# A change to a kernel

A Trainium2 kernel in raw Bass. Each change is traced through the code before it is run; then its result is given, and at the end why.

## The inputs

The reference program's inputs, by name, type and shape:

~~~text
x: float32 [3125, 128]
src: int32 [53125]
dst: int32 [53125]
edge_attr_32: float32 [53125, 32]
L0_gnn_Wq: float32 [128, 128]
L0_gnn_bq: float32 [128]
L0_gnn_Wk: float32 [128, 128]
L0_gnn_bk: float32 [128]
L0_gnn_Wv: float32 [128, 128]
L0_gnn_bv: float32 [128]
L0_gnn_We: float32 [32, 8]
L0_gnn_be: float32 [8]
L0_gnn_Wo: float32 [128, 128]
L0_gnn_bo: float32 [128]
L1_gnn_W: float32 [128, 128]
L1_gnn_b: float32 [128]
~~~

## The kernel

This version passes the check below. Parts that the changes do not touch are left out, as marked.

~~~python
from contextlib import ExitStack
import numpy as np
import concourse.bass as bass
from concourse import mybir
F32 = mybir.dt.float32
BF16 = mybir.dt.bfloat16
F16 = mybir.dt.float16
I32 = mybir.dt.int32
ALU = mybir.AluOpType
ACT = mybir.ActivationFunctionType
AX_X = mybir.AxisListType.X
P = 128
N = 3125
NT = 25
NPAD = NT * P
E = 53125
T = 13
GE = P * T
GROUPS = -(-E // GE)
H = 8
DH = 16
D = 128
EF = 32
C = H * (DH + 1)
HT = H * T
BIG = -1.0e30
# ... lines 27 to 30 left out
PCH = 5
CH = [(0, 4), (4, 8), (8, 12), (12, 13)]
NCH = len(CH)
# ... lines 34 to 39 stand in the diff
        self.nc, self.eng, self.sem, self.base, self.k = nc, eng, sem, base, 0
    def mark(self, ins):
        self.k += 1
        ins.then_inc(self.sem, 1)
    def sync(self):
        self.eng.wait_ge(self.sem, self.base + self.k)
    def then(self, ins):
        self.mark(ins)
        self.eng.wait_ge(self.sem, self.base + self.k)
    def check(self, total):
        assert self.k == total, (self.k, total)
def wait_apart(eng, sem, value, passed):
    if not isinstance(value, int):
        value = eng.to_reg(value)
    eng.wait_ge(*passed)
    eng.wait_ge(sem, value)
NA = 11
# ... lines 57 to 67 left out
TILES = GROUPS * T
DQ = 104
# ... lines 70 to 75 left out
    def then(ins):
        link.mark(ins)
        if meanwhile:
            meanwhile()
        link.sync()
# ... lines 81 to 84 left out
        then(nc_v.scalar_tensor_tensor(out=t, in0=t, scalar=-0.5, in1=v, op0=ALU.mult, op1=ALU.mult))
        then(nc_v.scalar_tensor_tensor(out=y, in0=t, scalar=1.5, in1=y, op0=ALU.add, op1=ALU.mult))
def build(nc, x, src_t, dst_t, dst_before, dst_after, dst_first, dst_run, src_run, attr, wqkv, bqkv, we, be, wo, bo, w1t, b1,
          ident_in, iota_in, imj_in, out):
    q_tab = nc.dram_tensor("q_tab", (NPAD, D), F32, kind="Internal").ap()
    kv_tab = nc.dram_tensor("kv_tab", (NPAD, 2 * D), F32, kind="Internal").ap()
# ... lines 91 to 96 left out
    line_tab = nc.dram_tensor("line_tab", (2 * GROUPS, P), BF16, kind="Internal").ap()
    dloc_tab = nc.dram_tensor("dloc_tab", (TILES, P), BF16, kind="Internal").ap()
    with ExitStack() as ctx:
        def sb(name, shape, dt=F32):
            return ctx.enter_context(nc.sbuf_tensor(name, shape, dt))
        def pb(name, shape, dt=F32):
            return ctx.enter_context(nc.psum_tensor(name, shape, dt))
        def sem(name):
            return ctx.enter_context(nc.semaphore(name))
        ident = sb("ident", [P, P])
        iota = sb("iota", [P, P])
        imj = sb("imj", [P, P])
# ... lines 109 to 111 left out
        wqkv_s = sb("wqkv_s", [P, 3 * D])
        bqkv_s = sb("bqkv_s", [P, 3 * D])
        we4 = sb("we4", [P, 4 * H])
        be_r = sb("be_r", [1, T, H])
        be_s = sb("be_s", [1, H])
# ... lines 117 to 120 left out
        dst_i = sb("dst_i", [P, GROUPS, T], I32)
        src_i = sb("src_i", [P, GROUPS, T], I32)
        before_i = sb("before_i", [P, GROUPS], I32)
        after_i = sb("after_i", [P, GROUPS], I32)
        first_i = sb("first_i", [P, GROUPS], I32)
# ... lines 126 to 130 left out
        dloc = sb("dloc", [P, GROUPS, T])
# ... lines 132 to 135 left out
        fwd_mask = sb("fwd_mask", [P, GROUPS, T])
        bwd_mask = sb("bwd_mask", [P, GROUPS, T])
        part_reset = sb("part_reset", [P, 2, GROUPS])
        part_rows = sb("part_rows", [2 * GROUPS, P], BF16)
        line = sb("line", [H, 2 * GROUPS, P], BF16)
        dloc_rows = sb("dloc_rows", [DQ, TILES // DQ, P], BF16)
# ... lines 142 to 147 left out
        nloc = sb("nloc", [P, GROUPS, T])
        oh_lo = sb("oh_lo", [P, 2, LO, T], BF16)
        xt = sb("xt", [P, NT, D + 1])
        xn = sb("xn", [P, 4, D])
        hT = sb("hT", [P, 2, D])
# ... lines 153 to 158 stand in the diff
        idx = sb("idx", [P, 2, T], I32)
        attr_s = sb("attr_s", [P, 2, 4, P])
# ... lines 161 to 163 left out
        S = sb("S", [P, 2, T, P])
# ... lines 165 to 245 left out
        ps_q = [pb(f"ps_q{i}", [P, 512]) for i in range(2)]
        ps_s = [pb(f"ps_s{i}", [P, 512]) for i in range(2)]
        ps_b = pb("ps_b", [P, 512])
        ps_r = pb("ps_r", [P, 512])
        ps_c = pb("ps_c", [P, 512])
        ps_f = pb("ps_f", [P, 512])
        p_bias = ps_c[:, 384:384 + HT]
        p_v1 = ps_b[0:H, 128:256]
        p_c1 = ps_b[:, 256:256 + H]
        p_v2 = ps_b[0:H, 288:416]
        p_c2 = ps_b[:, 416:416 + H]
        p_rc = ps_c[:, 0:C + 1]
# ... lines 258 to 263 stand in the diff
        s_line = sem("s_line")
        s_pool0 = sem("s_pool0")
        s_dv0 = sem("s_dv0")
        s_reset = sem("s_reset")
        s_reset8 = sem("s_reset8")
        s_base = sem("s_base")
        s_dloc = sem("s_dloc")
        s_dlocT = sem("s_dlocT")
        s_dlocrow = sem("s_dlocrow")
        s_dloc_st = sem("s_dloc_st")
        s_dlocb = [sem(f"s_dlocb{i}") for i in range(2)]
        s_part = sem("s_part")
        s_partT = sem("s_partT")
        s_partrow = sem("s_partrow")
        s_ber = sem("s_ber")
        s_zero = sem("s_zero")
        s_xn = sem("s_xn")
        s_xnT = sem("s_xnT")
        s_hT = sem("s_hT")
# ... lines 283 to 288 stand in the diff
        s_idx = sem("s_idx")
        s_attr = [sem(f"s_attr{i}") for i in range(2)]
        s_qwin = [sem(f"s_qwin{i}") for i in range(2)]
        s_xwin = [sem(f"s_xwin{i}") for i in range(2)]
        s_kv = [[sem(f"s_kv{i}_{c}") for c in range(NCH)] for i in range(2)]
# ... lines 294 to 296 left out
        s_nloc = sem("s_nloc")
# ... lines 298 to 316 left out
        s_wv = sem("s_wv")
# ... lines 318 to 345 left out
        s_faultsT = sem("s_faultsT")
        s_orderly = sem("s_orderly")
        s_idx1 = sem("s_idx1")
# ... lines 349 to 354 left out
        s_g1 = [sem(f"s_g1{i}") for i in range(2)]
        s_S1 = sem("s_S1")
        s_agg1 = sem("s_agg1")
# ... lines 358 to 365 left out
        (s_e_blank, s_e_init, s_e_idx, s_e_attr, s_e_rep, s_e_repT, s_e_bias, s_e_sc, s_e_scT, s_e_z, s_e_exp, s_e_wv,
         s_e_sum, s_e_new, s_e_own) = (s_stp, s_st, s_qt, s_prod, s_bias, s_sc, s_v1, s_v1T, s_cf, s_cfT, s_v2, s_v2T,
                                       s_cb, s_cbT, s_dA)
        s_e_got = s_kv[0]
# ... lines 370 to 372 left out
        (s_e_blank1, s_e_init1, s_e_idx1, s_e_put1, s_e_rep1, s_e_repT1, s_e_same1, s_e_sum1, s_e_new1, s_e_own1) = (
            s_dfac, s_fac, s_facd, s_z, s_p, s_wv, s_agg, s_agg1, s_rc, s_R)
        s_e_got1 = s_g1
        (s_n_got1, s_n_z1, s_n_ss1, s_n_norm1, s_n_th1, s_n_y1, s_n_put1, s_n_own1) = (
            s_xw1[0], s_zz1, s_ss1, s_norm1, s_th1, s_y1, s_yst, s_d1)
# ... lines 378 to 383 stand in the diff
        def h1_of(i):
            bank = [ps_q[0], ps_q[1], ps_s[0], ps_s[1], ps_b, ps_r, turned[1]][i // 4]
            return bank[:, i % 4 * D:(i % 4 + 1) * D]
        def known(g):
            return isinstance(g, int)
        def orderly(eng, passed):
            wait_apart(eng, s_orderly, 1, passed)
            return eng.to_reg(eng.value_load(orderly_i[0:1, 0:1], min_val=0, max_val=1))
        @block.sync
        def _(sp):
# ... lines 394 to 406 stand in the diff
                             (bo_s[:], bo), (w1_s[:], w1t), (b1_s[:], b1.partition_broadcast(P))):
                sp.dma_start(dst, src).then_inc(s_in, 16)
            sp.wait_ge(s_pool0, 1)
# ... lines 410 to 428 stand in the diff
                                     min_val=0, max_val=N - P)
            def load_dloc(g, b):
                if not (known(g) and g < 2):
                    wait_apart(sp, s_st, g - 1, (s_base, 1))
                sp.dma_start(dloc_b[:, b, :], dloc_tab.rearrange("(g t) p -> g (t p)", t=T)[bass.ds(g, 1), :]
                             .partition_broadcast(P)).then_inc(s_dlocb[b], 16)
# ... lines 435 to 455 left out
                sp.dma_start(x2_tab[bass.ds(w, P), :], x2[:, b, :]).then_inc(s_x2st, 16)
            in_order = orderly(sp, (s_base, 1))
# ... lines 458 to 465 stand in the diff
                sp.wait_ge(s_zero, 1)
# ... lines 467 to 483 left out
                store_nodes(GROUPS - 1, 1)
# ... lines 485 to 490 stand in the diff
                sp.dma_start(od_tab.rearrange("(p n) o -> p (n o)", n=NT), od_t[:]).then_inc(s_e_init, 16)
                with sp.Fori(0, TILES) as k:
                    wait_apart(sp, s_e_idx, 2 * k + 2, (s_base, 1))
                    sp.dma_start(e_attr, attr.rearrange("g (t e) p -> (g t) e p", e=EF)[bass.ds(k, 1)]
                                 .rearrange("o e p -> e (o p)")).then_inc(s_e_attr, 16)
                sp.wait_ge(s_e_put[0], 16 * TILES)
                sp.wait_ge(s_e_put[1], 16 * TILES)
# ... lines 498 to 504 left out
            for c in range(NT // PCH):
                rows = slice(PCH * c, PCH * c + PCH)
                sp.dma_start(xt[:, rows, :], node_rows(x2_tab)[:, rows, :]).then_inc(s_x2l[c], 16)
            sp.wait_ge(s_dinv, 1)
            sp.dma_start(dinv_tab.rearrange("(p n) o -> p (n o)", n=NT), dinv_t[:]).then_inc(s_dvst, 16)
            for c in range(NT // PCH):
                rows = slice(PCH * c, PCH * c + PCH)
                sp.wait_ge(s_hs, PCH * (c + 1))
                sp.dma_start(node_rows(hs_tab)[:, rows, :], hs_t[:, rows, :]).then_inc(s_hsst, 16)
# ... lines 514 to 536 left out
            with sp.Else():
# ... lines 538 to 540 left out
                sp.wait_ge(s_e_put1, 16 * TILES)
                def node_tile(n, rows=P):
# ... lines 543 to 546 left out
                    sp.dma_start(out[bass.ds(n * P, rows), :], y_out[0:rows, 0, :]).then_inc(s_n_put1, 16)
# ... lines 548 to 550 left out
                node_tile(NT - 1, N - (NT - 1) * P)
# ... lines 552 to 598 stand in the diff
            with pool.If_eq(in_order, 1):
# ... lines 600 to 603 left out
                    gather1(2 * m + 1, 1)
# ... lines 605 to 615 stand in the diff
        def _(dve):
# ... lines 617 to 622 left out
            pre.mark(V.memset(c1[:], BIG))
            pre.mark(V.memset(c2[:], BIG))
# ... lines 625 to 629 left out
            def stats(st, arrived):
                for c in range(NT // PCH):
                    dve.wait_ge(arrived[c], 16)
                    for i in range(PCH * c, PCH * c + PCH):
                        st.mark(V.bn_stats(st6[:, i, :], xt[:, i, 0:D]))
                    if c:
                        for i in range(PCH * (c - 1), PCH * c):
                            st.mark(V.bn_aggr(mv[:, i, :], st6[:, i, :]))
                    st.sync()
# ... lines 639 to 664 stand in the diff
            GT3 = [P, GROUPS, T]
            c0, c1_, c2_, c3 = 0, GROUPS * (T - 1), GROUPS * T, 2 * GROUPS * T
            c4, c5 = c3 + GROUPS + 2, c3 + GROUPS + 2 + DG * T
            def structure(i):
                pre.sync()
                if i == 2:
                    pre.mark(V.tensor_copy(first_f[:], first_i[:]))
# ... lines 672 to 692 left out
                if i == 9:
                    dve.wait_ge(s_dloc, 1)
                    pre.mark(V.scalar_tensor_tensor(out=checks[:, c2_:c3].rearrange("p (g t) -> p g t", g=GROUPS),
                                                    in0=dloc[:], scalar=float(P - 1), in1=fwd_mask[:], op0=ALU.is_gt,
                                                    op1=ALU.mult))
                if i == 10:
# ... lines 699 to 702 left out
                    pre.mark(V.tensor_scalar(checks[:, c3 + GROUPS + 1:c4], base_f[:, GROUPS - 1:], float(N - P), None,
# ... lines 704 to 731 stand in the diff
                return tile[:, g:g + 1] if known(g) else tile[:, bass.ds(g, 1)]
            def col3(tile, g):
                return (tile[:, g:g + 1, :] if known(g) else tile[:, bass.ds(g, 1), :]).rearrange("p g t -> p (g t)")
            def shift_matrix(g, b, used, ready):
                if not (known(g) and g < 2):
                    dve.wait_ge(used, g - 1)
                V.tensor_scalar(shift[:, b, :], imj[:], col(delta, g), None, ALU.is_equal).then_inc(ready, 1)
            def edge_one_hots(g, b, ready, t0):
                V.tensor_tensor(S[:, b, t0:T, :], col3(dloc, g)[:, t0:T].unsqueeze(2).to_broadcast([P, T - t0, P]),
                                iota[:].unsqueeze(1).to_broadcast([P, T - t0, P]), ALU.is_equal).then_inc(ready, 1)
            def row_one_hots(g, b):
# ... lines 743 to 745 left out
                V.tensor_scalar(ST[:, b].rearrange("p t e -> p (t e)"), dloc_b[:, b, :], imj[:, 0:1], None, ALU.is_equal)\
# ... lines 747 to 755 stand in the diff
            pre.then(V.tensor_copy(hi_f[:], part_i))
# ... lines 757 to 764 stand in the diff
                for i in parts:
                    oh, part, m = ((oh_hi, hi_f, HI), (oh_lo, lo_f, LO))[i]
                    V.tensor_tensor(oh[:, b], col3(part, g).unsqueeze(1).to_broadcast([P, m, T]),
                                    rep_hi[:, 0:m, :], ALU.is_equal).then_inc(s_oh, 1)
            def add_counts(g):
# ... lines 770 to 772 left out
                V.tensor_tensor(od_s[:], od_s[:], ps_f[0:HI, 3 * D:3 * D + LO], ALU.add).then_inc(s_od, 1)
# ... lines 774 to 781 left out
            def scores(g, b, st, more):
                def product(c):
                    t0, t1 = CH[c]
                    w = t1 - t0
                    dve.wait_ge(s_kv[b][c], 16 * w * ((g - b) // 2 + 1) if known(g) else (g + (2 - b)) * (8 * w))
# ... lines 787 to 789 left out
                    V.tensor_tensor(prod[:, c % 2, 0:w, :], kv[:, b, t0:t1, 0:D],
                                    ps_q[c % 2][:, 0:w * D].rearrange("p (t d) -> p t d", d=D), ALU.mult).then_inc(s_prod, 1)
                def per_head(c):
                    t0, t1 = CH[c]
# ... lines 794 to 806 left out
                V.tensor_tensor(sc[:], sc[:], p_bias.rearrange("p (t h) -> p h t", h=H), ALU.add).then_inc(s_sc, 1)
# ... lines 808 to 813 stand in the diff
                    source_one_hots(g + 1, 1 - b, (1,))
# ... lines 815 to 821 left out
            def backward(g, b, st):
# ... lines 823 to 825 left out
                V.tensor_tensor_scan(out=flat(bx)[:, ::-1], data0=reset8(bwd_reset8, g), data1=flat(f2)[:, ::-1],
                                     initial=BIG, op0=ALU.add, op1=ALU.max).then_inc(s_v2, 1)
# ... lines 828 to 831 left out
            def scan_partitions_back(g, b, st):
                dve.wait_ge(s_v2T, g + 1)
                V.tensor_tensor_scan(out=c2[:, 0:P][:, ::-1], data0=lines(g + GROUPS), data1=p_v2[:, ::-1],
                                     initial=BIG, op0=ALU.add, op1=ALU.max).then_inc(s_cb, 1)
# ... lines 836 to 838 left out
            def shifted(g, b, st):
# ... lines 840 to 842 left out
                V.tensor_tensor(z[:], sc[:], tmp8[:], ALU.subtract).then_inc(s_z, 1)
# ... lines 844 to 882 left out
            def step(g, b, edges=True, nodes=True, more=True, far=True):
                A = Steps(nc, dve, s_dA, NA * g)
# ... lines 885 to 961 left out
            def node_tile(n):
# ... lines 963 to 967 left out
                V.tensor_tensor(agn[:].rearrange("p (h d) -> p h d", h=H), old3[:, :, 0:DH],
                                rden[:].unsqueeze(2).to_broadcast([P, H, DH]), ALU.mult).then_inc(s_n_agn, 1)
                dve.wait_ge(s_n_o, n + 1)
                V.tensor_tensor(x2[:, 0, 0:D], ps_f[:, D:2 * D], e_kv[:, 0:D], ALU.add).then_inc(s_n_x2, 1)
                V.tensor_copy(x2[:, 0, D:D + 1], e_old[:, H + C:SC]).then_inc(s_n_x2, 1)
                st.check(NN)
            def edge_tile1(k):
# ... lines 975 to 977 left out
                V.tensor_scalar(same_dst, ps_s[0][:, 0:P], e_ids[:, 0:1], None, ALU.is_equal).then_inc(s_e_same1, 1)
# ... lines 979 to 981 left out
                V.tensor_tensor(e_new[:, 0:D], e_old[:, 0:D], ps_r[:, 0:D], ALU.add).then_inc(s_e_new1, 1)
                dve.wait_ge(s_e_put1, 16 * k + 16)
            def node_tile1(n):
# ... lines 985 to 993 left out
                st.then(V.tensor_scalar(a_, y_, 1e15, th[:], ALU.min, ALU.mult))
# ... lines 995 to 1001 stand in the diff
                step(1, 1)
# ... lines 1003 to 1005 left out
                step(GROUPS - 2, 0, far=False)
# ... lines 1007 to 1012 stand in the diff
                V.memset(e_new[:, 0:H], BIG).then_inc(s_e_blank, 1)
                V.memset(od_t[:], 0.0).then_inc(s_e_blank, 1)
                dve.wait_ge(s_e_init, 16 * (NT + 1))
                with dve.Fori(0, TILES) as k:
# ... lines 1017 to 1020 left out
            set_idx(1, 0, s_idx1)
            set_idx(3, 1, s_idx1)
# ... lines 1023 to 1122 left out
            def pair(n, j, more=True, far=True):
                out_rows(2 * n, 0, more=more)
                if far:
                    dve.wait_ge(s_g1[j], 8 * T * (n + 2 - j))
# ... lines 1127 to 1142 left out
            with dve.Else():
                V.memset(e_new, 0.0).then_inc(s_e_blank1, 1)
                dve.wait_ge(s_e_init1, 16 * NT)
                with dve.Fori(0, TILES) as k:
                    edge_tile1(k)
                with dve.Fori(0, NT) as n:
                    node_tile1(n)
# ... lines 1150 to 1165 stand in the diff
                for c in chunks:
                    t0, t1 = CH[c]
                    for t in range(t0, t1):
                        A.activation(S[:, b, t, :], iota[:], ACT.Abs, bias=nloc[:, g, t:t + 1] if known(g) else
                                     nloc[:, bass.ds(g, 1), t:t + 1].rearrange("p g t -> p (g t)")).then_inc(s_Sab, 1)
                    act.wait_ge(s_Sab, TA * g + t1)
                    A.activation(S[:, b, t0:t1, :], S[:, b, t0:t1, :], ACT.Relu, bias=1.0, scale=-1.0).then_inc(s_Sa, 1)
            def agg_copy(g):
# ... lines 1174 to 1176 left out
                A.copy(agT[:], ps_f[:, 0:D]).then_inc(s_agT, 1)
            def carry_factor(g):
                act.wait_ge(s_dfac, g + 1)
                A.activation(fac[:], dfac[:], ACT.Exp).then_inc(s_fac, 1)
            def weights(g):
# ... lines 1182 to 1184 left out
                A.activation(wv[:, :, 0:C].rearrange("p t (h e) -> p h t e", e=DH + 1)[:, :, :, DH], z[:], ACT.Exp)\
                    .then_inc(s_p, 1)
            def step(g, b, nodes=True, more=True):
                if more:
                    one_hots(g + 1, 1 - b, (0, 1))
                carry_factor(g)
                weights(g)
                if nodes:
# ... lines 1193 to 1204 stand in the diff
                with act.Fori(0, GROUPS // 2 - 1) as n:
                    step(2 * n + 1, 1)
# ... lines 1207 to 1209 left out
            with act.Else():
                with act.Fori(0, TILES) as k:
                    wait_apart(act, s_e_z, 2 * k + 2, (s_reset, 2))
                    A.activation(e_exp[:], e_exp[:], ACT.Exp).then_inc(s_e_exp, 1)
                with act.Fori(0, NT) as n:
                    wait_apart(act, s_n_agTp, n + 1, (s_reset, 2))
                    A.copy(agT[:], ps_f[:, 0:D]).then_inc(s_n_agT, 1)
            for i in range(NT):
# ... lines 1218 to 1220 left out
                A.activation(hT[:, i % 2, :], turned[i % 2][:, 0:D], ACT.Relu).then_inc(s_h2T, 1)
                if i == 0:
                    act.wait_ge(s_dinv, 1)
                A.activation(b1d[:, i, :], b1_s[:], ACT.Copy, scale=dinv_t[:, i:i + 1]).then_inc(s_b1d, 1)
            act.wait_ge(s_nc, 1)
            A.activation(lnv[:], rat[:], ACT.Ln, bias=1.0).then_inc(s_ln, 1)
            def norm_part(g):
                act.wait_ge(s_norm1, g + 1)
                A.activation(th[:], nrm[:], ACT.Tanh).then_inc(s_th1, 1)
            def one_hots1(n, j):
                if not (known(n) and n < 2):
                    act.wait_ge(s_agg1, 2 * n - 2)
# ... lines 1233 to 1239 left out
            def count_copies(n, banks):
                if 0 in banks and not (known(n) and n == 0):
                    act.wait_ge(s_agg1, 2 * n - 1)
# ... lines 1243 to 1264 left out
            with act.Else():
                with act.Fori(0, NT) as n:
                    wait_apart(act, s_n_z1, n + 1, (s_reset, 2))
                    A.activation(hsq[:, 0, :], agn[:], ACT.Square, accum_out=ss[:]).then_inc(s_n_ss1, 1)
                    wait_apart(act, s_n_norm1, n + 1, (s_reset, 2))
                    A.activation(th[:], nrm[:], ACT.Tanh).then_inc(s_n_th1, 1)
# ... lines 1271 to 1277 stand in the diff
                    pe.wait_ge(s_hT, i - 1)
                M.transpose(ps_s[i % 2][:, 0:D], xn[:, i % 4, :], ident[:]).then_inc(s_xnT, 1)
            turn_tile(0)
            for i in range(NT):
# ... lines 1282 to 1300 stand in the diff
                    if not (known(g) and g == 0):
                        pe.wait_ge(s_sc, g)
                    M.matmul(p_bias, ones_row[:], be_r[:].rearrange("p t h -> p (t h)"), start=True, stop=False)
                    pe.wait_ge(s_attr[b], 32 * ((g - b) // 2 + 1) if known(g) else (g + (2 - b)) * 16)
                for k in parts:
                    r, w = (P, 4 * H) if k < 3 else (EF, H)
                    mm = M.matmul(p_bias[:, 4 * H * k:4 * H * k + w], attr_s[0:r, b, k, :], we4[0:r, 0:w],
# ... lines 1308 to 1310 left out
            def query(g, b, chunks):
                if 0 in chunks:
                    pe.wait_ge(s_qwin[b], 16 * ((g - b) // 2 + 1) if known(g) else (g + (2 - b)) * 8)
                for c in chunks:
                    t0, t1 = CH[c]
# ... lines 1316 to 1323 left out
            def turned_front(g):
                pe.wait_ge(s_v1, g + 1)
                M.transpose(p_v1, f1[:, :, T - 1], ident[:]).then_inc(s_v1T, 1)
            def window_sums(g, b, edges=True):
                pe.wait_ge(s_wv, 2 * g + 1)
# ... lines 1329 to 1344 left out
            def step(g, b, edges=True, nodes=True, more=True):
# ... lines 1346 to 1351 left out
                if edges:
                    wait_apart(pe, s_cf, g + 1, (s_part, 1))
                    M.transpose(p_c1, c1[:, b, 0:P], ident[0:H, 0:H]).then_inc(s_cfT, 1)
# ... lines 1355 to 1362 left out
                    M.transpose(p_v2, bx[:, :, 0], ident[:]).then_inc(s_v2T, 1)
                    wait_apart(pe, s_cb, g + 1, (s_part, 1))
                    M.transpose(p_c2, c2[:, 1:P + 1], ident[0:H, 0:H]).then_inc(s_cbT, 1)
                if edges and more:
                    query(g + 1, 1 - b, (0,))
                if nodes:
                    pe.wait_ge(s_agn, g)
                    M.transpose(ps_f[:, 0:D], agn[:], ident[:]).then_inc(s_agTp, 1)
                if edges and more:
                    bias(g + 1, 1 - b, (0, 1))
                    query(g + 1, 1 - b, (1,))
                if nodes:
                    pe.wait_ge(s_agT, g)
                    if not (known(g) and g == 1):
                        pe.wait_ge(s_x2, 2 * g - 2)
                    M.matmul(ps_f[:, D:2 * D], ones_row[:], bo_s[:], start=True, stop=False)
# ... lines 1379 to 1384 stand in the diff
            with pe.If_eq(in_order, 1):
                bias(0, 0, (0, 1, 2, 3))
# ... lines 1387 to 1395 left out
            with pe.Else():
                past = (s_part, 1)
                with pe.Fori(0, TILES) as k:
                    wait_apart(pe, s_e_rep, 2 * k + 2, past)
                    M.transpose(ps_s[0][:, 0:P], dst_rep, ident[:])
                    M.transpose(ps_s[0][:, P:2 * P], src_rep, ident[:]).then_inc(s_e_repT, 1)
                    wait_apart(pe, s_e_attr, 16 * k + 16, past)
                    M.matmul(ps_b[:, 0:H], ones_row[:], be_s[:], start=True, stop=False)
                    M.matmul(ps_b[:, 0:H], e_attr, we4[0:EF, 0:H], start=False, stop=True).then_inc(s_e_bias, 1)
# ... lines 1405 to 1410 left out
                    M.matmul(ps_r[:, C + 1:C + 2], same_src, e_wv[:, C:C + 1], start=True, stop=True).then_inc(s_e_sum, 1)
                with pe.Fori(0, NT) as n:
                    wait_apart(pe, s_n_agn, n + 1, past)
                    M.transpose(ps_f[:, 0:D], agn[:], ident[:]).then_inc(s_n_agTp, 1)
# ... lines 1415 to 1483 left out
def kernel(**inputs):
# ... lines 1485 to 1487 left out
    def filled(v, rows, value=0):
# ... lines 1489 to 1495 left out
    src = filled(a["src"], GROUPS * GE, N)
    dst = filled(a["dst"], GROUPS * GE, N)
    runs = dst.reshape(GROUPS * P, T)
    before = np.concatenate([np.full(1, -1, np.int32), runs[:-1, T - 1]]).reshape(GROUPS, P).T
    after = np.concatenate([runs[1:, 0], np.full(1, -1, np.int32)]).reshape(GROUPS, P).T
    attr = filled(a["edge_attr_32"], GROUPS * GE).reshape(GROUPS, P, T * EF).transpose(0, 2, 1)
    rows, cols = np.indices((P, P)).astype(np.float32)
# ... lines 1503 to 1526 left out
~~~

## The check

Each version is built for the chip and then run in the instruction-level simulator with its race detector on. The run must end, and the outputs must be finite and agree with the reference within bounds. A version can fail by a data race, a semaphore race, a deadlock, NaN or inf, wrong values, a read of memory that it has not written, or a refusal by the build. The simulator fills memory that was never written with NaN and refuses most reads of bytes that still belong to an earlier tile.

## Change 1, to the kernel above

~~~diff
--- before.py
+++ after.py
@@ -34,6 +34,7 @@
 TA = CH[2][1]
 HALF = 7
 TB = CH[2][0]
+LASTCUT = 3
 TV = T - 2
 class Steps:
     def __init__(self, nc, eng, sem, base):
@@ -153,6 +154,7 @@
         st6 = sb("st6", [P, NT, 6])
         mv = sb("mv", [P, NT, 2])
         ve = sb("ve", [P, NT])
+        neg_mean = sb("neg_mean", [P, NT])
         rs_a = sb("rs_a", [P, NT])
         rs_t = sb("rs_t", [P, NT])
         qkv = sb("qkv", [P, 2, PCH, 3 * D])
@@ -258,6 +260,9 @@
         p_fb = ps_c[:, 256:256 + H]
         s_in = sem("s_in")
         s_w = sem("s_w")
+        s_id = sem("s_id")
+        s_wq = sem("s_wq")
+        s_mean = sem("s_mean")
         s_xin = [sem(f"s_xin{i}") for i in range(NT // PCH)]
         s_od_st = sem("s_od_st")
         s_line_st = sem("s_line_st")
@@ -283,6 +288,7 @@
         s_qkvp = sem("s_qkvp")
         s_qkv = sem("s_qkv")
         s_tab = [sem(f"s_tab{i}") for i in range(2)]
+        s_kvt = [sem(f"s_kvt{i}") for i in range(2)]
         s_oh = sem("s_oh")
         s_hist = sem("s_hist")
         s_od = sem("s_od")
@@ -378,6 +384,7 @@
         block = ctx.enter_context(nc.Block())
         def node_rows(tab):
             return tab.rearrange("(p n) d -> p n d", n=NT)
+        qkv_banks = [ps_q[0], ps_q[1], ps_r, ps_c]
         sum_banks = [ps_r, ps_f]
         count_banks = [ps_q[0], ps_q[1], ps_s[0], ps_s[1], ps_b, ps_c]
         turned = [ps_f, ps_c]
@@ -394,13 +401,16 @@
             for c in range(NT // PCH):
                 rows = slice(PCH * c, PCH * c + PCH)
                 sp.dma_start(xt[:, rows, 0:D], node_rows(x)[:, rows, :]).then_inc(s_xin[c], 16)
-            for dst, src in ((wqkv_s[:], wqkv), (bqkv_s[:], bqkv.partition_broadcast(P)), (ident[:], ident_in)):
-                sp.dma_start(dst, src).then_inc(s_w, 16)
-            for dst, src in ((iota[:], iota_in), (imj[:], imj_in),
+                if c == 0:
+                    sp.dma_start(ident[:], ident_in).then_inc(s_id, 16)
+                if c == 2:
+                    sp.dma_start(wqkv_s[:], wqkv).then_inc(s_w, 16)
+            sp.dma_start(bqkv_s[:], bqkv.partition_broadcast(P)).then_inc(s_w, 16)
+            for dst, src in ((first_i[:], dst_first.partition_broadcast(P)),
                              (dst_i[:].rearrange("p g t -> p (g t)"), dst_t),
                              (src_i[:].rearrange("p g t -> p (g t)"), src_t),
                              (before_i[:], dst_before), (after_i[:], dst_after),
-                             (first_i[:], dst_first.partition_broadcast(P)),
+                             (iota[:], iota_in), (imj[:], imj_in),
                              (dst_run_i, dst_run.rearrange("p (g t) -> p g t", g=DG)),
                              (src_run_i[:].rearrange("p g t -> p (g t)"), src_run),
                              (be_s[:], be), (wo_s[:], wo),
@@ -410,19 +420,20 @@
             for k in range(4):
                 sp.dma_start(we4[EF * k:EF * k + EF, H * k:H * k + H], we).then_inc(s_in, 16)
             for c in range(NT // PCH):
+                rows = slice(PCH * c, PCH * c + PCH)
+                if c == NT // PCH - 1:
+                    sp.wait_ge(s_qkv, PCH * c + LASTCUT)
+                    sp.dma_start(node_rows(kv_tab)[:, PCH * c:PCH * c + LASTCUT, :], qkv[:, c % 2, 0:LASTCUT, D:3 * D])\
+                        .then_inc(s_kvt[c % 2], 16)
                 sp.wait_ge(s_qkv, PCH * (c + 1))
-                rows = slice(PCH * c, PCH * c + PCH)
+                cut = rows.start + (LASTCUT if c == NT // PCH - 1 else 0)
+                sp.dma_start(node_rows(kv_tab)[:, cut:rows.stop, :], qkv[:, c % 2, cut - rows.start:, D:3 * D])\
+                    .then_inc(s_kvt[c % 2], 16)
                 sp.dma_start(node_rows(q_tab)[:, rows, :], qkv[:, c % 2, :, 0:D]).then_inc(s_tab[c % 2], 16)
-                sp.dma_start(node_rows(kv_tab)[:, rows, :], qkv[:, c % 2, :, D:3 * D]).then_inc(s_tab[c % 2], 16)
-            sp.wait_ge(s_partrow, 2)
-            sp.dma_start(line_tab, part_rows[:]).then_inc(s_line_st, 16)
-            sp.wait_ge(s_line_st, 16)
-            sp.dma_start(line[:], line_tab.partition_broadcast(H)).then_inc(s_line, 16)
-            sp.wait_ge(s_dlocrow, 1)
-            sp.dma_start(dloc_tab.rearrange("(c q) p -> q c p", q=DQ), dloc_rows[:]).then_inc(s_dloc_st, 16)
+                if c == 2:
+                    sp.wait_ge(s_dlocrow, 1)
+                    sp.dma_start(dloc_tab.rearrange("(c q) p -> q c p", q=DQ), dloc_rows[:]).then_inc(s_dloc_st, 16)
             sp.wait_ge(s_base, 1)
-            sp.wait_ge(s_tab[0], 32 * 3)
-            sp.wait_ge(s_tab[1], 32 * 2)
             sp.wait_ge(s_dloc_st, 16)
             def base_of(g):
                 return sp.value_load(base_i[0:1, g:g + 1] if known(g) else base_i[0:1, bass.ds(g, 1)],
@@ -458,8 +469,14 @@
             with sp.If_eq(in_order, 1):
                 load_dloc(0, 0)
                 load_dloc(1, 1)
+                sp.wait_ge(s_partrow, 2)
+                sp.dma_start(line_tab, part_rows[:]).then_inc(s_line_st, 16)
+                sp.wait_ge(s_tab[0], 16 * 3)
+                sp.wait_ge(s_tab[1], 16 * 2)
                 load_edges(0, 0)
                 load_edges(1, 1)
+                sp.wait_ge(s_line_st, 16)
+                sp.dma_start(line[:], line_tab.partition_broadcast(H)).then_inc(s_line, 16)
                 load_dloc(2, 0)
                 load_nodes(0, 0)
                 load_nodes(1, 1)
@@ -485,6 +502,9 @@
                 sp.wait_ge(s_x2st, 16 * GROUPS)
                 sp.wait_ge(s_pad, 16)
             with sp.Else():
+                sp.wait_ge(s_tab[0], 16 * 3)
+                sp.wait_ge(s_tab[1], 16 * 2)
+                sp.wait_ge(s_partrow, 2)
                 sp.wait_ge(s_e_blank, 3)
                 for i in range(NT):
                     sp.dma_start(state_tab[P * i:P * i + P, :], e_new).then_inc(s_e_init, 16)
@@ -552,47 +572,53 @@
         @block.gpsimd
         def _(pool):
             nc.gpsimd.memset(we4[:], 0.0).then_inc(s_pool0, 1)
-            pool.wait_ge(s_tab[0], 32 * 3)
-            pool.wait_ge(s_tab[1], 32 * 2)
+            pool.wait_ge(s_pool0, 1)
+            def tables():
+                pool.wait_ge(s_kvt[0], 16 * 4)
+                pool.wait_ge(s_kvt[1], 16 * 2)
             def at(j):
                 return bass.IndirectOffsetOnAxis(ap=e_idx[:, j:j + 1], axis=0)
             def gather(g, b):
-                wait_apart(pool, s_idx, g + 1, (s_tab[0], 32 * 3))
+                wait_apart(pool, s_idx, g + 1, (s_pool0, 1))
                 for c, (t0, t1) in enumerate(CH):
                     if c in (0, 2) and not (known(g) and g < 2):
-                        wait_apart(pool, s_wv, 2 * g - 3 + c // 2, (s_tab[0], 32 * 3))
+                        wait_apart(pool, s_wv, 2 * g - 3 + c // 2, (s_pool0, 1))
                     for t in range(t0, t1):
                         if t == HALF:
-                            wait_apart(pool, s_kv[b][c], 32 * (g - b) + 16 * (t - t0), (s_tab[0], 32 * 3))
+                            wait_apart(pool, s_kv[b][c], 32 * (g - b) + 16 * (t - t0), (s_pool0, 1))
                         pool.indirect_dma_start(out=kv[:, b, t, :], out_offset=None, in_=kv_tab,
                                                 in_offset=bass.IndirectOffsetOnAxis(ap=idx[:, b, t:t + 1], axis=0))\
                             .then_inc(s_kv[b][c], 16)
-            in_order = orderly(pool, (s_tab[0], 32 * 3))
+            in_order = orderly(pool, (s_pool0, 1))
             with pool.If_eq(in_order, 1):
+                tables()
                 gather(0, 0)
                 gather(1, 1)
                 with pool.Fori(1, GROUPS // 2) as n:
                     gather(2 * n, 0)
                     gather(2 * n + 1, 1)
             with pool.Else():
+                tables()
+                pool.wait_ge(s_tab[0], 16 * 3)
+                pool.wait_ge(s_tab[1], 16 * 2)
                 pool.wait_ge(s_e_init, 16 * (NT + 1))
                 with pool.Fori(0, TILES) as k:
-                    wait_apart(pool, s_e_idx, 2 * k + 2, (s_tab[0], 32 * 3))
+                    wait_apart(pool, s_e_idx, 2 * k + 2, (s_pool0, 1))
                     for i, (rows, tab, j) in enumerate(((e_query, q_tab, 0), (e_kv, kv_tab, 1), (e_old, state_tab, 0),
                                                         (e_od[:, 0:1], od_tab, 1))):
                         pool.indirect_dma_start(out=rows, out_offset=None, in_=tab, in_offset=at(j)).then_inc(s_e_got[i], 16)
-                    wait_apart(pool, s_e_new, k + 1, (s_tab[0], 32 * 3))
+                    wait_apart(pool, s_e_new, k + 1, (s_pool0, 1))
                     pool.indirect_dma_start(out=state_tab, out_offset=at(0), in_=e_new, in_offset=None).then_inc(s_e_put[0], 16)
                     pool.indirect_dma_start(out=od_tab, out_offset=at(1), in_=e_od[:, 1:2], in_offset=None)\
                         .then_inc(s_e_put[1], 16)
             pool.wait_ge(s_hsst, 16 * (NT // PCH))
             def gather1(n, j):
-                wait_apart(pool, s_idx1, n + 1, (s_tab[0], 32 * 3))
+                wait_apart(pool, s_idx1, n + 1, (s_pool0, 1))
                 if not (known(n) and n < 2):
-                    wait_apart(pool, s_agg1, 2 * n - 2, (s_tab[0], 32 * 3))
+                    wait_apart(pool, s_agg1, 2 * n - 2, (s_pool0, 1))
                 for t in range(T):
                     if t == HALF:
-                        wait_apart(pool, s_g1[j], 8 * T * (n - j) + 16 * t, (s_tab[0], 32 * 3))
+                        wait_apart(pool, s_g1[j], 8 * T * (n - j) + 16 * t, (s_pool0, 1))
                     pool.indirect_dma_start(out=kv[:, j, t, 0:D], out_offset=None, in_=hs_tab,
                                             in_offset=bass.IndirectOffsetOnAxis(ap=idx[:, j, t:t + 1], axis=0))\
                         .then_inc(s_g1[j], 16)
@@ -605,11 +631,11 @@
             with pool.Else():
                 pool.wait_ge(s_e_init1, 16 * NT)
                 with pool.Fori(0, TILES) as k:
-                    wait_apart(pool, s_e_idx1, 2 * k + 2, (s_tab[0], 32 * 3))
+                    wait_apart(pool, s_e_idx1, 2 * k + 2, (s_pool0, 1))
                     pool.indirect_dma_start(out=e_kv[:, 0:D], out_offset=None, in_=hs_tab, in_offset=at(1)).then_inc(s_e_got1[0], 16)
                     pool.indirect_dma_start(out=e_old[:, 0:D], out_offset=None, in_=sum_tab, in_offset=at(0))\
                         .then_inc(s_e_got1[1], 16)
-                    wait_apart(pool, s_e_new1, k + 1, (s_tab[0], 32 * 3))
+                    wait_apart(pool, s_e_new1, k + 1, (s_pool0, 1))
                     pool.indirect_dma_start(out=sum_tab, out_offset=at(0), in_=e_new[:, 0:D], in_offset=None)\
                         .then_inc(s_e_put1, 16)
         @block.vector
@@ -639,26 +665,32 @@
                 for i in range(NT - PCH, NT):
                     st.mark(V.bn_aggr(mv[:, i, :], st6[:, i, :]))
                 st.sync()
-            stats(pre, s_xin)
+            for c in range(NT // PCH):
+                dve.wait_ge(s_xin[c], 16)
+                for i in range(PCH * c, PCH * c + PCH):
+                    pre.mark(V.bn_stats(st6[:, i, :], xt[:, i, 0:D]))
+                pre.sync()
+                for i in range(PCH * c, PCH * c + PCH):
+                    pre.mark(V.bn_aggr(mv[:, i, :], st6[:, i, :]))
+                pre.sync()
+                V.tensor_scalar(neg_mean[:, PCH * c:PCH * c + PCH], mv[:, PCH * c:PCH * c + PCH, 0], -1.0, None, ALU.mult)\
+                    .then_inc(s_mean, 1)
+                if c == 2:
+                    dve.wait_ge(s_w, 16 * 2)
+                    V.tensor_scalar(wqkv_s[:, 0:D], wqkv_s[:, 0:D], DH ** -0.5, None, ALU.mult).then_inc(s_wq, 1)
+                    pre.mark(V.tensor_scalar(bqkv_s[:, 0:D], bqkv_s[:, 0:D], DH ** -0.5, None, ALU.mult))
             pre.then(V.tensor_scalar(ve[:], mv[:, :, 1], EPS_LN, None, ALU.add))
             rsqrt(pre, rs_a[:], ve[:], rs_t[:])
-            dve.wait_ge(s_w, 16 * 3)
-            pre.mark(V.tensor_scalar(wqkv_s[:, 0:D], wqkv_s[:, 0:D], DH ** -0.5, None, ALU.mult))
-            pre.then(V.tensor_scalar(bqkv_s[:, 0:D], bqkv_s[:, 0:D], DH ** -0.5, None, ALU.mult))
-            def norm_tile(i):
-                if i >= 4:
-                    dve.wait_ge(s_xnT, i - 3)
-                V.tensor_scalar(xn[:, i % 4, :], xt[:, i, 0:D], mv[:, i, 0:1], rs_a[:, i:i + 1],
-                                ALU.subtract, ALU.mult).then_inc(s_xn, 1)
             def qkv_tile(i):
                 c = i // PCH
                 dve.wait_ge(s_qkvp, i + 1)
                 if i % PCH == 0 and c >= 2:
-                    dve.wait_ge(s_tab[c % 2], 32 * (c // 2))
-                V.tensor_tensor(qkv[:, c % 2, i % PCH, :], ps_q[i % 2][:, 0:3 * D], bqkv_s[:],
-                                ALU.add).then_inc(s_qkv, 1)
-            for i in range(3):
-                norm_tile(i)
+                    dve.wait_ge(s_tab[c % 2], 16 * (c // 2))
+                    dve.wait_ge(s_kvt[c % 2], 16 * (c // 2))
+                V.scalar_tensor_tensor(out=qkv[:, c % 2, i % PCH, :], in0=qkv_banks[i % 4][:, 0:3 * D], scalar=rs_a[:, i:i + 1],
+                                       in1=bqkv_s[:], op0=ALU.mult, op1=ALU.add).then_inc(s_qkv, 1)
+            qkv_tile(0)
+            qkv_tile(1)
             dve.wait_ge(s_in, 16 * 18)
             set_idx(0, 0, s_idx)
             set_idx(1, 1, s_idx)
@@ -704,28 +736,34 @@
                                              ALU.is_lt))
                 if i == 11:
                     V.tensor_reduce(faults[:], checks, AX_X, ALU.add).then_inc(s_faults, 1)
+                if i == 12:
+                    pre.mark(V.tensor_tensor(part_reset[:, 0, :], dst_i[:, :, T - 1], before_i[:], ALU.not_equal))
+                    pre.mark(V.tensor_tensor(part_reset[:, 1, :], dst_i[:, :, 0], after_i[:], ALU.not_equal))
+                if i == 13:
+                    V.tensor_scalar(part_reset[:], part_reset[:], BIG, None, ALU.mult).then_inc(s_part, 1)
                 if i == 20:
                     dve.wait_ge(s_faultsT, 1)
                     pre.then(V.tensor_reduce(faults_row[:, 0:1], ps_b[0:1, 0:P], AX_X, ALU.add))
                     V.tensor_scalar(orderly_i[:], faults_row[:, 0:1], 0.5, None, ALU.is_lt).then_inc(s_orderly, 1)
             for i in range(NT):
-                if i + 3 < NT:
-                    norm_tile(i + 3)
-                qkv_tile(i)
+                if i >= 2:
+                    qkv_tile(i)
                 structure(i)
             pre.mark(V.tensor_tensor(ofirst[:], first_f[:], base_f[:], ALU.subtract))
-            pre.mark(V.tensor_tensor(part_reset[:, 0, :], dst_i[:, :, T - 1], before_i[:], ALU.not_equal))
-            pre.mark(V.tensor_tensor(part_reset[:, 1, :], dst_i[:, :, 0], after_i[:], ALU.not_equal))
             pre.mark(V.tensor_tensor(fwd_reset[:, :, 1:], dst_i[:, :, 1:], dst_i[:, :, :-1], ALU.not_equal))
             pre.mark(V.memset(fwd_reset[:, :, 0:1], 1.0))
             pre.mark(V.tensor_tensor(bwd_reset[:, :, :-1], dst_i[:, :, 1:], dst_i[:, :, :-1], ALU.not_equal))
             pre.mark(V.memset(bwd_reset[:, :, T - 1:T], 1.0))
-            pre.mark(V.tensor_tensor(fwd_mask[:], dst_i[:], before_i[:].unsqueeze(2).to_broadcast(GT3), ALU.not_equal))
-            pre.then(V.tensor_tensor(bwd_mask[:], dst_i[:], after_i[:].unsqueeze(2).to_broadcast(GT3), ALU.not_equal))
-            V.tensor_scalar(nloc[:], dloc[:], -1.0, None, ALU.mult).then_inc(s_nloc, 1)
-            V.tensor_scalar(part_reset[:], part_reset[:], BIG, None, ALU.mult).then_inc(s_part, 1)
+            pre.sync()
             V.tensor_scalar(fwd_reset[:], fwd_reset[:], BIG, None, ALU.mult).then_inc(s_reset, 1)
             V.tensor_scalar(bwd_reset[:], bwd_reset[:], BIG, None, ALU.mult).then_inc(s_reset, 1)
+            dve.wait_ge(s_partT, 1)
+            V.tensor_copy(part_rows[0:GROUPS, :], ps_b[0:GROUPS, 0:P]).then_inc(s_partrow, 1)
+            V.tensor_copy(part_rows[GROUPS:, :], ps_b[GROUPS:2 * GROUPS, 0:P][:, ::-1]).then_inc(s_partrow, 1)
+            pre.mark(V.tensor_tensor(fwd_mask[:], dst_i[:], before_i[:].unsqueeze(2).to_broadcast(GT3), ALU.not_equal))
+            pre.mark(V.tensor_tensor(bwd_mask[:], dst_i[:], after_i[:].unsqueeze(2).to_broadcast(GT3), ALU.not_equal))
+            V.tensor_scalar(nloc[:], dloc[:], -1.0, None, ALU.mult).then_inc(s_nloc, 1)
+            pre.sync()
             pre.mark(V.tensor_scalar(fwd_mask[:], fwd_mask[:], BIG, None, ALU.mult))
             pre.then(V.tensor_scalar(bwd_mask[:], bwd_mask[:], BIG, None, ALU.mult))
             def col(tile, g):
@@ -747,9 +785,6 @@
                     .then_inc(s_st, 1)
             shift_matrix(0, 0, None, s_S)
             edge_one_hots(0, 0, s_S, TA)
-            dve.wait_ge(s_partT, 1)
-            V.tensor_copy(part_rows[0:GROUPS, :], ps_b[0:GROUPS, 0:P]).then_inc(s_partrow, 1)
-            V.tensor_copy(part_rows[GROUPS:, :], ps_b[GROUPS:2 * GROUPS, 0:P][:, ::-1]).then_inc(s_partrow, 1)
             pre.mark(V.tensor_copy(iota_b[:], iota[:]))
             pre.mark(V.tensor_copy(rep_hi[:], iota[:, 0:LO].unsqueeze(2).to_broadcast([P, LO, T])))
             pre.then(V.tensor_scalar(part_i, src_i[:], 6, None, ALU.logical_shift_right))
@@ -757,8 +792,6 @@
             pre.then(V.tensor_scalar(part_i, src_i[:], LO - 1, None, ALU.bitwise_and))
             pre.then(V.tensor_copy(lo_f[:], part_i))
             pre.mark(V.memset(od_s[:], 0.0))
-            dve.wait_ge(s_reset8, 2 * H)
-            dve.wait_ge(s_line, 16)
             def source_one_hots(g, b, parts=(0, 1)):
                 if 0 in parts and not (known(g) and g < 2):
                     dve.wait_ge(s_hist, g - 1)
@@ -808,6 +841,9 @@
                 if more:
                     source_one_hots(g + 1, 1 - b, (0,))
                 dve.wait_ge(s_sc, g + 1)
+                if known(g) and g == 0:
+                    dve.wait_ge(s_reset8, 2 * H)
+                    dve.wait_ge(s_line, 16)
                 V.tensor_tensor_scan(out=flat(f1), data0=reset8(fwd_reset8, g), data1=flat(sc), initial=BIG,
                                      op0=ALU.add, op1=ALU.max).then_inc(s_v1, 1)
                 if more:
@@ -995,7 +1031,7 @@
                 V.scalar_tensor_tensor(out=y_out[:, 0, :], in0=agn[:], scalar=a_, in1=xwin[:, 0, 0:D],
                                        op0=ALU.mult, op1=ALU.add).then_inc(s_n_y1, 1)
                 st.check(NN1)
-            in_order = orderly(dve, (s_tab[0], 32))
+            in_order = orderly(dve, (s_tab[0], 16))
             with dve.If_eq(in_order, 1):
                 row_one_hots(0, 0)
                 step(0, 0, nodes=False)
@@ -1007,6 +1043,7 @@
                 step(GROUPS - 1, 1, more=False, far=False)
                 step(GROUPS, 0, edges=False)
             with dve.Else():
+                dve.wait_ge(s_reset8, 2 * H)
                 dve.wait_ge(s_Sa, NCH - 1)
                 V.memset(e_new, 0.0).then_inc(s_e_blank, 1)
                 dve.wait_ge(s_e_blank, 1)
@@ -1150,16 +1187,28 @@
         @block.scalar
         def _(act):
             A = nc.scalar
+            def centred(i):
+                if i % PCH == 0:
+                    act.wait_ge(s_mean, i // PCH + 1)
+                if i >= 4:
+                    act.wait_ge(s_xnT, i - 3)
+                A.activation(xn[:, i % 4, :], xt[:, i, 0:D], ACT.Relu, bias=neg_mean[:, i:i + 1]).then_inc(s_xn, 1)
+            for i in range(2):
+                centred(i)
             for i in range(NT):
+                if i + 2 < NT:
+                    centred(i + 2)
                 act.wait_ge(s_xnT, i + 1)
                 if i >= 2:
                     act.wait_ge(s_qkvp, i - 1)
-                A.activation(hT[:, i % 2, :], ps_s[i % 2][:, 0:D], ACT.Relu).then_inc(s_hT, 1)
-            act.wait_ge(s_dlocT, TILES // DQ)
-            A.copy(dloc_rows[:].rearrange("q c p -> q (c p)"), ps_f[0:DQ, :]).then_inc(s_dlocrow, 1)
-            act.wait_ge(s_in, 16 * 18)
-            for t in range(T):
-                A.copy(be_r[:, t, :], be_s[:]).then_inc(s_ber, 1)
+                A.copy(hT[:, i % 2, :], ps_s[i % 2][:, 0:D]).then_inc(s_hT, 1)
+                if i == 14:
+                    act.wait_ge(s_dlocT, TILES // DQ)
+                    A.copy(dloc_rows[:].rearrange("q c p -> q (c p)"), ps_f[0:DQ, :]).then_inc(s_dlocrow, 1)
+                if i == 17:
+                    act.wait_ge(s_in, 16 * 18)
+                    for t in range(T):
+                        A.copy(be_r[:, t, :], be_s[:]).then_inc(s_ber, 1)
             def one_hots(g, b, chunks):
                 if 0 in chunks and not (known(g) and g < 2):
                     act.wait_ge(s_agg, g - 1)
@@ -1193,12 +1242,12 @@
                     agg_copy(g - 1)
                 if more:
                     one_hots(g + 1, 1 - b, (2,))
-            act.wait_ge(s_nloc, 1)
-            one_hots(0, 0, (0, 1, 2))
             act.wait_ge(s_reset, 2)
             for h in range(H):
                 A.copy(fwd_reset8[:, :, h, :], fwd_reset[:]).then_inc(s_reset8, 1)
                 A.copy(bwd_reset8[:, :, h, :], bwd_reset[:, :, ::-1]).then_inc(s_reset8, 1)
+            act.wait_ge(s_nloc, 1)
+            one_hots(0, 0, (0, 1, 2))
             in_order = orderly(act, (s_reset, 2))
             with act.If_eq(in_order, 1):
                 step(0, 0, nodes=False)
@@ -1271,7 +1320,7 @@
         @block.tensor
         def _(pe):
             M = nc.tensor
-            pe.wait_ge(s_w, 16 * 3)
+            pe.wait_ge(s_id, 16)
             def turn_tile(i):
                 pe.wait_ge(s_xn, i + 1)
                 if i >= 2:
@@ -1282,19 +1331,23 @@
                 if i + 1 < NT:
                     turn_tile(i + 1)
                 pe.wait_ge(s_hT, i + 1)
-                if i >= 2:
-                    pe.wait_ge(s_qkv, i - 1)
-                M.matmul(ps_q[i % 2][:, 0:3 * D], hT[:, i % 2, :], wqkv_s[:], start=True, stop=True).then_inc(s_qkvp, 1)
+                if i == 0:
+                    pe.wait_ge(s_w, 16 * 2)
+                    pe.wait_ge(s_wq, 1)
+                if i >= 4:
+                    pe.wait_ge(s_qkv, i - 3)
+                M.matmul(qkv_banks[i % 4][:, 0:3 * D], hT[:, i % 2, :], wqkv_s[:], start=True, stop=True).then_inc(s_qkvp, 1)
                 if i == 15:
                     pe.wait_ge(s_in, 16 * 18)
                     pe.wait_ge(s_faults, 1)
                     M.transpose(ps_b[0:1, 0:P], faults[:], ident[:]).then_inc(s_faultsT, 1)
-                if i == NT - 1:
+                if i == 12:
                     pe.wait_ge(s_dloc, 1)
                     for c in range(TILES // DQ):
                         M.transpose(ps_f[0:DQ, c * P:(c + 1) * P],
                                     dloc[:].rearrange("p g t -> p (g t)")[:, c * DQ:(c + 1) * DQ], ident[:]).then_inc(s_dlocT, 1)
             pe.wait_ge(s_part, 1)
+            pe.wait_ge(s_orderly, 1)
             M.transpose(ps_b[0:2 * GROUPS, 0:P], part_reset[:].rearrange("p k g -> p (k g)"), ident[:]).then_inc(s_partT, 1)
             def bias(g, b, parts):
                 if 0 in parts:
@@ -1379,6 +1432,7 @@
                     M.matmul(ps_f[:, D:2 * D], agT[:], wo_s[:], start=False, stop=True).then_inc(s_o, 1)
                 if edges and more:
                     bias(g + 1, 1 - b, (2, 3))
+            pe.wait_ge(s_qkv, NT)
             pe.wait_ge(s_ber, T)
             pe.wait_ge(s_dlocrow, 1)
             in_order = orderly(pe, (s_part, 1))
~~~

### Trace

1. The diff, in order.
- Constant `LASTCUT`; buffer `neg_mean` (100 bytes per partition); semaphores `s_id`, `s_wq`, `s_mean`, `s_kvt[2]`; list `qkv_banks` = ps_q0, ps_q1, ps_r, ps_c.
- SP: `ident` moves to `s_id`, `s_w` keeps two loads, and the `s_in` list is reordered. Table stores are split over `s_tab` and `s_kvt`, the last kv store in two parts. The dloc store goes to c == 2; the line store and load go inside the If; the table waits go into both branches.
- Pool: `s_pool0` becomes the passed semaphore; `tables()` is added.
- DVE: statistics per chunk, `neg_mean`, qkv as product plus bias. `part_reset` moves to structure 12/13, resets and part rows come earlier, and the `s_reset8` and `s_line` waits move.
- ACT: centring with Relu, a plain copy into `hT`, dloc rows at i == 14, `be_r` at 17, reset8 before one-hots.
- PE: waits, four banks, dloc transposes at i == 12, `s_orderly` before the part transpose, `s_qkv` NT at the end.

2. Arithmetic. Is Relu before scaling the same value? Old: relu((x-mean)*rs). New: relu(x-mean) through the matmul, then times `rs_a[:, i:i + 1]`, plus bias. rs is positive and constant along a row, and output partition p of tile i is the node whose factor is used. The values agree to fp32 rounding. Only the q columns of the bias and of the weights are scaled by DH**-0.5, as before.

3. Operands. The ACTIVATE computes func(scale*in + bias) with a [P,1] pointer bias, by the Trainium skill's ScalarE page. `scalar_tensor_tensor` has one PSUM tensor and one SBUF tensor. `mv[:, 5c:5c+5, 0]` and `neg_mean` are both [P,5].

4. Who writes before reads? Chunk 0: DVE waits `s_xin[0]`, 5 bn_stats, sync, 5 bn_aggr, sync, `neg_mean`, s_mean = 1. ACT centred(0) waits 1; centred(5) waits 2; centred(20) waits 5. `bqkv_s` is marked at c == 2 and the following `pre.then` waits for it, before qkv_tile(0). `wqkv_s` is scaled after s_w = 32, and PE waits `s_w` 32 and `s_wq` 1 before matmul 0. `ident` is covered by `s_id`. Closed.

5. Ring of xn, ps_s, hT. ACT trip 0: centred(2), s_xnT 1, copy. PE: turn 0, turn 1 (s_xn 2, given before ACT's loop), s_hT 1, matmul 0. Trip 12: centred(14) waits s_xnT 11, so tile 10 has left slot 2. The copy into hT[0] waits s_qkvp 11, so matmul 10 is complete. Turn 13 waits s_hT 12, so tile 11 has been copied from ps_s[1]. Trip 24 issues no centred and no turn. No cycle.

6. PSUM banks. Matmul 4 waits s_qkv 1 and reuses ps_q0; matmul 24 waits 21 and reuses ps_q0 after tile 20 was read. Each product is 384 fp32 in a 512 bank. Can ps_r or ps_c be taken early by `bias(0, ...)`, which writes ps_c? `pe.wait_ge(s_qkv, NT)` stands before it. Faults, part rows and dloc use ps_b and ps_f, outside the four.

7. ps_f and ps_b. TILES = 416, four transposes fill ps_f's 512 columns at i == 12. DVE itself waits `s_dloc` at structure 9, so its producer is earlier in the flow and needs no matmul past 9. ACT at i == 14 waits s_dlocT 4. Any matmul into ps_f follows PE's `s_dlocrow` wait. For ps_b, faultsT is at i == 15 and needs structure 11; DVE reads it at structure 20 with `pre.then`, then gives `s_orderly`. PE waits for that before the part transpose. The DVE part-row copies precede the first f1 scan, hence p_v1. No conflict of bank or order.

8. Table semaphores. s_tab[0] gets chunks 0, 2, 4 = 48; s_tab[1] 32. s_kvt[0] gets 1+1+2 stores = 64; s_kvt[1] 32. qkv_tile(10) waits 16 on both kinds, qkv_tile(20) waits 32. The first chunk 4 store needs s_qkv 23, after that wait, so no later increment can fill it. The last stores cover rows 20..22 and 23..24 from slots 0:3 and 3:5. Waits for all 64, 48 and 32 are totals. Closed.

9. Does SP's wait for `s_dlocrow` at c == 2 block DVE? Chunks 0 to 2 have been stored by then; qkv_tile(15) needs chunk 1 and qkv_tile(20) chunk 2. ACT reaches i == 14 without SP. The 14 loads of the list plus four `we4` loads make `s_in` 288 = 16*18, issued before these stores. No deadlock.

10. `part_reset`: marked at structure 12, synced on entry to 13, scaled in place, `s_part` 1. Reset arrays are synced, scaled, `s_reset` 2. DVE then waits `s_partT`; PE reaches it once matmul 24 and `s_orderly` are done. The masks are marked, synced, scaled. ACT expands resets, then waits `s_nloc`, which DVE gives with no wait for ACT's expansion.

11. `line` and reset8. The first use as reset is the scan in scores at g = 0, and the two waits stand directly before it in that known step. SP stores `line_tab` after s_partrow 2, waits `s_line_st`, then loads `line`, all before `load_dloc(2, 0)`, whose wait is s_st 1 from `row_one_hots(0, 0)`. The Else branch never loads `line`; its DVE waits s_reset8 16 before blanking.

12. Do dloc loads 0 and 1 come too early? They follow `s_dloc_st` 16, so dloc_tab is complete. They no longer follow partrow; whether `dloc_b` shares bytes with anything is in unprinted declarations. `load_edges` is also unprinted; `s_tab` totals protect q_tab, and kv_tab is read by gathers after `tables()`.

13. Passed semaphores: Pool has waited s_pool0 1 itself; DVE has waited s_tab[0] 16 in qkv_tile(10). Both stay satisfied. ACT's new reads of `xt` end before s_xn 25, which leads through s_xnT, s_hT, s_qkvp, s_qkv and s_tab to SP's later loads into `xt`. Closed. A pre total or a remaining wait on the old `s_w` 48 would be unprinted; none is visible.

14. Weighing: no printed line shows a fault. The riskiest new access is the use of ps_c and ps_r as product banks next to the first bias matmul; `pe.wait_ge(s_qkv, NT)` closes it. The remaining doubt lies in unprinted aliases and counts. The forecast is a pass.

Verdict before the run: it passes the check (chance of passing: 83 in 100).

### Result

The version passed the check. It also gave the right result on a Trainium2 chip.

## Why change 1 passed

A near version failed with a data race:

~~~text
PsumBankConflict: PSUM bank conflict (core 0): PE WRITE(ps_b) and the earlier DVE READ(ps_b) both use PSUM bank 4, partitions 0-31, and nothing orders them: the earlier instruction is DVE instruction #133 and engine PE is only synchronized with DVE instructions through #132.
Prior Instruction I-1605 : DVE TensorReduce wait:S[s_faultsT]>=1 out=[dt.float32@faults_row_set:[[128, 1], [1, 1]]] in=[dt.float32@ps_b_set:[[512, 1], [1, 128]]] op=AluOpType.add axis=AxisListType.X  update:S[s_dv0]++1
[cut]
~~~

From that version to this one:

~~~diff
--- before.py
+++ after.py
@@ -1348,4 +1348,5 @@
                                     dloc[:].rearrange("p g t -> p (g t)")[:, c * DQ:(c + 1) * DQ], ident[:]).then_inc(s_dlocT, 1)
             pe.wait_ge(s_part, 1)
+            pe.wait_ge(s_orderly, 1)
             M.transpose(ps_b[0:2 * GROUPS, 0:P], part_reset[:].rearrange("p k g -> p (k g)"), ident[:]).then_inc(s_partT, 1)
             def bias(g, b, parts):
@@ -1432,4 +1433,5 @@
                 if edges and more:
                     bias(g + 1, 1 - b, (2, 3))
+            pe.wait_ge(s_qkv, NT)
             pe.wait_ge(s_ber, T)
             pe.wait_ge(s_dlocrow, 1)
~~~

The easiest place to break is `ps_b`. The faults transpose writes its partition 0 at `i == 15`. DVE reads it in `structure(20)` with `V.tensor_reduce(faults_row[:, 0:1], ps_b[0:1, 0:P], ...)`. The part transpose then writes `ps_b[0:2 * GROUPS, 0:P]`.

In the earlier kernel `s_part` was raised after the whole tile loop, so `pe.wait_ge(s_part, 1)` also covered that read. This change raises it at structure 13, seven trips before the read. PE's last DVE wait in its loop is `s_qkv` 21, reached by `qkv_tile(20)`, which is issued just before that reduce. It is likely the message's #132.

The near version lacks `pe.wait_ge(s_orderly, 1)`, and its message names exactly this pair: PE WRITE(ps_b) against DVE instruction #133, the TensorReduce waiting on `s_faultsT`. The read ends in `pre.then`, before the instruction that raises `s_orderly`, so the added wait orders it.

The deciding rule, that a write and another engine's read of one bank and quadrant need an order, comes from the message. The Trainium skill's PSUM page agrees.

The near version also lacks `pe.wait_ge(s_qkv, NT)`, which puts tile 23's read of `ps_c` before `bias(0, ...)`. The message does not concern it, and its removal alone is not run.

The trace in hindsight. Step 7 decided it: DVE reads `ps_b` at structure 20 with `pre.then`, then gives `s_orderly`, and PE waits for that before the part transpose. The near version's message confirms this hazard.



Step 14 ranked the `ps_c` and `ps_r` banks as riskiest, while the run that failed broke on `ps_b`; step 6 does close the former with `s_qkv` NT. Step 7 inferred the place of `s_dloc`'s producer from left-out lines, and step 12 left `dloc_b` aliases and `load_edges` open. Step 13 left a pre total open. For this version the pass in the simulator settles those as doubts about the check, and the chip run gave the right result.

To carry over. When a semaphore's increment moves earlier, list every read that its old position also covered. Check that each later PSUM write into the same bank and quadrant waits on something raised after that read completes.
